# A change to a kernel

A Trainium2 kernel in raw Bass. Each change is traced through the code before it is run; then its result is given, and at the end why.

## The inputs

From the reference program:

~~~python
kernel_name = 'mk_early_fusion_embed_d1_tok_img768_r4_0c78fc'
~~~

The reference program's inputs, by name, type and shape:

~~~text
x: float32 [32, 64, 64, 3]
x_txt: int32 [32, 77]
itok_BS_0_99: int32 [32, 77]
itok_BS_1_36498: int32 [32, 77]
itok_BS_0_2047: int32 [32, 77]
fside_BS_concept_values: float32 [32, 77]
mask_BS_f1_0: float32 [32, 77]
mask_BS_i2_0: int32 [32, 77]
L0_tok_W: float32 [768, 192]
L0_tok_b: float32 [192]
L0_tok_pos_emb: float32 [16, 192]
L0_txt_concept_emb: float32 [12500, 192]
L0_txt_segment_emb: float32 [3, 192]
L0_txt_w_age: float32 [1, 16]
L0_txt_phi_age: float32 [1, 16]
L0_txt_merge_w: float32 [193, 192]
L0_txt_merge_b: float32 [192]
L0_txt_proj_w: float32 [240, 192]
L0_txt_proj_b: float32 [192]
L0_attn_W_Q: float32 [12, 192, 64]
L0_attn_b_Q: float32 [12, 64]
L0_attn_W_K: float32 [12, 192, 64]
L0_attn_b_K: float32 [12, 64]
L0_attn_W_V: float32 [12, 192, 64]
L0_attn_b_V: float32 [12, 64]
L0_attn_W_O: float32 [12, 64, 192]
L0_attn_b_O: float32 [192]
L0_ffn_ln1_g: float32 [192]
L0_ffn_ln1_b: float32 [192]
L0_ffn_qkv_w: float32 [192, 576]
L0_ffn_proj_w: float32 [192, 192]
L0_ffn_proj_b: float32 [192]
L0_ffn_ln2_g: float32 [192]
L0_ffn_ln2_b: float32 [192]
L0_ffn_gate_w: float32 [192, 8]
L0_ffn_gate_b: float32 [8]
L0_ffn_w1: float32 [8, 192, 768]
L0_ffn_b1: float32 [8, 768]
L0_ffn_w2: float32 [8, 768, 192]
L0_ffn_b2: float32 [8, 192]
~~~

## The kernel

This version passes the check below. Parts that the changes do not touch are left out, as marked.

~~~python
import math
from contextlib import ExitStack
import numpy as np
import concourse.bass as bass
from concourse import mybir
ALU = mybir.AluOpType
ACT = mybir.ActivationFunctionType
AX = mybir.AxisListType
F32 = mybir.dt.float32
I32 = mybir.dt.int32
F32R = mybir.dt.float32r
B, S_TXT, N_PATCH = 32, 77, 16
S = S_TXT + N_PATCH
D = 192
HALF = D // 2
VOCAB, N_SEG, T_EMB, MAX_POS = 12500, 3, 16, 512
HEADS, DH1, DH2 = 12, 64, 16
E, FF = 8, 768
EPS = 1e-5
NEG = -1e30
TT = 112
NT = B * S_TXT // TT
assert NT * TT == B * S_TXT
PEEL = 8
PATCH, IMG = 16, 64
KP = PATCH * PATCH * 3
# ... lines 27 to 29 left out
G = 4
NG = B // G
SL = 96
GT = G * SL
UH = 4
UN = HEADS // UH
PAIRS = HEADS * DH1 // 128
SIXES = 2
TOPK = 2
ROW = D + 2
REGION = -(-(B * S + 128) // 128) * 128
SLOTS = TOPK * B * S
NTILE = -(-SLOTS // 128) + E - 1 + (-(-SLOTS // 128) + E - 1) % 2
W_COLS = 2 * FF + FF // 128 * D + D
SPARE = NTILE - SLOTS // 128 + 1
XS_ROWS = E * REGION + SPARE * 128
Y_ROWS = SLOTS + (E + SPARE) * 128
LP, CJ = 124, 6
NP_ = B * S // (LP * CJ)
ROUTE = 28
ROUTE_SEL = 17
MAGIC = 1.5 * 2.0 ** 23
# ... lines 52 to 54 left out
def at_least(eng, sem, value):
    if not isinstance(value, int) or value > 0:
        eng.wait_ge(sem, value)
class Body:
    def __init__(self, n, i):
        self.n, self.i = n, i
        self.has_a, self.has_b, self.has_c, self.has_n = parts_of(n)
        self.fills, self.units = fills_of(n), units_of(n)
        self.steps = len(self.units) + LAG_PROJ + 2
        self.units_before = count_before(n, i, units_of, 1)
        self.fills_before = count_before(n, i, fills_of, 1) + 2
        self.bank_fills_before = count_before(n, i, fills_of, 2) + 1
    def fill(self, *label):
        k = self.fills.index(label)
        return k % 2, self.fills_before + k, self.bank_fills_before + k // 2
FIRST_FULL, LAST_FULL = 2, NG - 2
NORM_STEP = 4
LAG_T, LAG_PV, LAG_PROJ = 3, 4, 6
def parts_of(n):
    return n < NG, 1 <= n <= NG, n >= 2, n < NG - 1
def count_before(n, i, of, per):
    first = sum(len(of(m)) for m in range(n)) // per
    if isinstance(i, int):
        return first
    each = len(of(n)) // per
    return i * each + (first - n * each)
def units_of(n):
    a, b, _, _ = parts_of(n)
    return [(kind, g, u) for g in range(G) for u in range(UN) for kind, on in (("a", a), ("b", b)) if on]
def posts_of(n, step):
    units, found = units_of(n), []
    for lag in (LAG_PROJ + 1, LAG_PROJ):
        k = step - lag
        if 0 <= k < len(units) and units[k][2] == UN - 1:
            kind, g, _ = units[k]
            if lag == LAG_PROJ:
                found += [("zT", g, 0), ("zT", g, 1)] if kind == "a" else [("z2T", g)]
            else:
                found += [("wo", g)] if kind == "a" else [("pj", g)]
    if parts_of(n)[3] and step == len(units) + 1:
        found += [("nT", 0), ("nT", 1)]
    return found
def front_of(n):
    a, b, c, _ = parts_of(n)
    part = {"q": a, "k": a, "v": a, "yT": b, "q2": b, "k2": b, "v2": b, "h2T": c, "gate": c, "rank": c}
    f = [(w, k) for k in range(PAIRS) for w in ("q", "k")]
    f += [("v", 0, 0), ("v", 0, 1), ("h2T", 0), ("v", 1, 0), ("h2T", 1), ("v", 1, 1), ("yT", 0), ("v", 2, 0), ("yT", 1), ("v", 2, 1),
          ("gate",), ("v", 3, 0), ("q2", 0), ("k2", 0), ("v", 3, 1), ("q2", 1), ("k2", 1), ("v2", 0), ("v2", 1), ("rank",)]
    return [label for label in f if part[label[0]]]
def fills_of(n):
    return front_of(n) + [label for step in range(len(units_of(n)) + LAG_PROJ + 2) for label in posts_of(n, step)]
def program(nc, t, out):
    def dram(name, shape):
        return nc.dram_tensor(name, shape, F32, kind="Internal").ap()
    txt_d = dram("txt_d", [B * S_TXT, D])
    img_d = dram("img_d", [B * N_PATCH, D])
    ord_d = dram("ord_d", [B, S_TXT])
# ... lines 112 to 115 left out
    with ctx:
        scope = [ctx]
        def sb(name, shape, dt=F32):
            return scope[0].enter_context(nc.sbuf_tensor(name, shape, dt))
        def sem(name):
            return ctx.enter_context(nc.semaphore(name))
        banks = [ctx.enter_context(nc.psum_tensor(f"bank{k}", [128, 512], F32)) for k in range(8)]
# ... lines 123 to 147 left out
        earlier = sb("earlier", [SL, SL])
        head_rows = sb("head_rows", [HALF, HEADS // SIXES])
# ... lines 150 to 152 left out
        h_in = sb("h_in", [SL, G, D])
        nT = sb("nT", [HALF + 1, 2, GT])
        v1 = sb("v1", [SL, G, HEADS, DH1 + 1])
        k2bd = sb("k2bd", [HALF, HEADS, G, SL])
        v2 = sb("v2", [SL, G, HEADS, DH2 + 1])
# ... lines 158 to 176 left out
        n0 = sb("n0", [SL, G, D])
# ... lines 178 to 223 left out
        eT = sb("eT", [SL, 2, UH * SL])
# ... lines 225 to 230 left out
        rc = {n: sb(f"rc_{n}", [SL, G]) for n in ("m1", "i1", "m2", "i2", "gap", "ex", "den", "w1", "w2")}
# ... lines 232 to 247 left out
        moe_scope.close()
        s = {n: sem(n) for n in """vco_loaded tokens_loaded sine_rows_loaded text_w_loaded img_loaded
            order_chain order_stored order_loaded img_w_loaded img_sel_ready tok_staged tokT_done tok_ready ids_ready masks_ready arg_chain arg_ready sines_ready
            f1_cols_ready gathered_first gathered_rest ident_ready pool_chain pool_consts attn_pool_consts
            patchT_done patchT_out img_done img_ready img_stored
            f1_ready f1T_done f1T_ready merge_done blend_half merged sines_copied f2T_done f2T_ready feat_done gelu_done seg_chain text_ready
            text_stored0 text_stored1 attn_w_loaded attn_vec_ready qkv_w_loaded weights_split nT_hi
            h_loaded res_ready keep_ready n1pb_ready
            fill_done fill_free0 fill_free1 score_done score_out smax_done shifted exp_done et_done et_out pv_done zinv_done z_out
            r_ready r_stored route gap_ready ex_ready pos_ready rows_copied scattered runsum_ready counts_done tables
            tables_ready tails_stored0 tails_stored1 spare_stored zero_rows_ready attn_end moe_ones
            xt_loaded0 xt_loaded1 xt_loaded2 xt_loaded3 xT_done xT_ready up_done0 up_done1 w1_copied0 w1_copied1 hid_ready0 hid_ready1
            down_done y_biased y_ready y_stored0 y_stored1
            r_loaded0 r_loaded1 r_loaded2 r_loaded3 ya_loaded0 ya_loaded1 ya_loaded2 ya_loaded3 yb_loaded0 yb_loaded1
            last_chain last_out out_stored apart""".split()}
        for e in range(E):
            s[f"expert_loaded{e}"] = sem(f"expert_loaded{e}")
        for k in range(4):
            for n in ("stats", "mv", "var", "rstd", "norm"):
                s[f"ln{k}_{n}"] = sem(f"ln{k}_{n}")
        g_bank, s_bank, t_bank, z_bank = banks[0:2], banks[2:4], banks[4:6], banks[6:8]
        def patch_source(k):
            return t["x"][8 * k:8 * k + 8].rearrange("b (ph i) (pw j) c -> (b ph) pw i (j c)", i=PATCH, j=PATCH)
        def img_loads():
            return [(w_img[:], t["L0_tok_W"].rearrange("(c p) d -> p c d", p=128)),
                    (img_add[0:N_PATCH, :], t["L0_tok_pos_emb"]),
                    (img_add[N_PATCH:N_PATCH + 1, :], t["L0_tok_b"].unsqueeze(0))]
        def text_loads():
            pairs = [(w_merge[:, 0, :], t["L0_txt_merge_w"][0:C1, :]),
                     (w_merge[0:C1 - 1, 1, :], t["L0_txt_merge_w"][C1:D + 1, :]),
                     (w_merge[C1 - 1:C1, 1, :], t["L0_txt_merge_b"].unsqueeze(0)),
                     (w_feat[:, 0, :], t["L0_txt_proj_w"][0:C2, :]),
                     (w_feat[0:C2 - 2, 1, :], t["L0_txt_proj_w"][C2:, :]),
                     (w_feat[C2 - 2:C2 - 1, 1, :], t["L0_txt_proj_b"].unsqueeze(0)),
                     (w_feat[C2 - 1:C2, 1, :], t["L0_txt_proj_b"].unsqueeze(0))]
            pairs += [(seg_rows[:, k, :], t["L0_txt_segment_emb"][k:k + 1, :].broadcast_to([TT, D])) for k in range(N_SEG)]
            return pairs
# ... lines 285 to 301 left out
        def qkv_loads():
            pairs = [(wv[HALF:HALF + 1, 1, :], t["L0_attn_b_V"].rearrange("h e -> (h e)").unsqueeze(0))]
            for c in range(2):
                for to, name in ((wq, "L0_attn_W_Q"), (wk_, "L0_attn_W_K"), (wv, "L0_attn_W_V")):
                    pairs.append((to[0:HALF, c, :].rearrange("p (h e) -> p h e", h=HEADS), t[name][:, c * HALF:(c + 1) * HALF, :].rearrange("h d e -> d h e")))
            return pairs
        def expert_loads(e):
            cols = experts_w[:, e]
            return [(cols[0:HALF, 0:2 * FF].rearrange("p (c f) -> p c f", c=2), t["L0_ffn_w1"][e].rearrange("(c p) f -> p c f", p=HALF)),
                    (cols[HALF:HALF + 1, 0:2 * FF].rearrange("p (c f) -> p c f", c=2), t["L0_ffn_b1"][e:e + 1, :].unsqueeze(1).broadcast_to([1, 2, FF])),
                    (cols[:, 2 * FF:2 * FF + FF // 128 * D].rearrange("p (c d) -> p c d", d=D), t["L0_ffn_w2"][e].rearrange("(c p) d -> p c d", p=128)),
                    (cols[:, W_COLS - D:], t["L0_ffn_b2"][e:e + 1, :].broadcast_to([128, D]))]
        def expert_cols(e, first, count):
            return experts_w[:, bass.ds(e, 1), first:first + count].rearrange("p a b -> p (a b)")
        def text_steps(eng, step, before_drain=None):
            for k in range(PEEL):
                step(k // 2, k % 2)
            with eng.Fori(PEEL // 2, NT // 2) as i:
                for p in range(2):
                    step(i, p)
            for k in range(NT, NT + 6):
                if k == NT + 1 and before_drain:
                    before_drain()
                step(k // 2, k % 2)
        def tile_at(i, p, lag):
            if isinstance(i, int) and not 0 <= 2 * i + p - lag < NT:
                return None
            return i * 2 + (p - lag), (p - lag) % 2
        def attn_bodies(eng, body):
            for n in range(FIRST_FULL + 1):
                body(Body(n, n))
            with eng.Fori(FIRST_FULL + 1, LAST_FULL + 1) as i:
                body(Body(FIRST_FULL, i))
            for n in range(LAST_FULL + 1, NG + 2):
                body(Body(n, n))
        def expert_steps(eng, step):
            for k in range(E):
                step(k // 4, k % 4)
            with eng.Fori(E // 4, NTILE // 4) as i:
                for p in range(4):
                    step(i, p)
            for k in range(NTILE // 4 * 4, NTILE + 2):
                step(k // 4, k % 4)
        def xtile_at(i, p, lag):
            if isinstance(i, int) and not 0 <= 4 * i + p - lag < NTILE:
                return None
            return i * 4 + (p - lag), (p - lag) % 4
        def store_tails(eng, k):
            eng.wait_ge(s["tables_ready"], 1)
            eng.wait_ge(s["zero_rows_ready"], 1)
            for e in range(k, E, 2):
                row = eng.value_load(tail_row[0:1, e:e + 1], min_val=0, max_val=E * REGION - 128)
                eng.dma_start(xs_d[bass.ds(row, 128), :], zero_rows[:, e, :]).then_inc(s[f"tails_stored{k}"], 16)
        def copy_w1(eng, copy, h, i, p):
            if (at := xtile_at(i, p, -1)) is None:
                return
            tile, place = at
            if isinstance(tile, int) and tile < E:
                eng.wait_ge(s[f"expert_loaded{tile}"], 16 * len(expert_loads(tile)))
            now = eng.value_load(tile_expert[0:1, bass.ds(tile, 1)], min_val=0, max_val=E - 1)
            at_least(eng, s[f"up_done{h}"], tile - 1)
            half = slice(h * (FF // 2), (h + 1) * (FF // 2))
            copy(w1_now[:, place % 2, :, half], expert_cols(now, 0, 2 * FF)[0:HALF + 1].rearrange("p (c f) -> p c f", c=2)[:, :, half]).then_inc(s[f"w1_copied{h}"], 1)
        def half_count(i, p, lag):
            return i * 2 + (p - lag) // 2
        def evacuated(eng, b, *label):
            bank, _, before = b.fill(*label)
            eng.wait_ge(s[f"fill_free{bank}"], before + 1)
        def filled(eng, b, *label):
            bank, before, _ = b.fill(*label)
            eng.wait_ge(s["fill_done"], before + 1)
            return g_bank[bank], s[f"fill_free{bank}"]
        def wait_apart(eng, sem, value):
            at_least(eng, sem, value)
            if not isinstance(value, int):
                eng.sem_inc(s["apart"], 1)
# ... lines 378 to 380 left out
            def flat_tokens(a):
                return a.rearrange("b s -> (b s)").rearrange("(n k) -> n k", k=TT)
# ... lines 383 to 404 left out
            def load_h(g):
                at_least(sp, s["ln0_norm"], g * G)
                at_least(sp, s["res_ready"], g)
                sp.dma_start(h_in[0:N_PATCH, :, :], img_d.rearrange("(b s) d -> s b d", s=N_PATCH)[:, bass.ds(g * G, G), :]).then_inc(s["h_loaded"], 16)
                sp.dma_start(h_in[N_PATCH:S, :, :], txt_d.rearrange("(b s) d -> s b d", s=S_TXT)[:, bass.ds(g * G, G), :]).then_inc(s["h_loaded"], 16)
            def store_text(i, p):
                if (at := tile_at(i, p, 5)) is not None:
                    tile, par = at
                    sp.wait_ge(s["text_ready"], tile + 1)
                    sp.dma_start(txt_d[bass.ds(tile * TT, TT), :], txt_h[:, par, :]).then_inc(s[f"text_stored{par}"], 16)
            def load_first_group():
                sp.wait_ge(s["img_stored"], 64)
                for par in range(2):
                    sp.wait_ge(s[f"text_stored{par}"], 16 * (NT // 2 - 3))
                sp.wait_ge(s["attn_pool_consts"], 1)
                load_h(0)
# ... lines 421 to 423 left out
            def body(b):
                if b.has_n:
                    load_h(b.i + 1)
                if b.has_b:
                    g = b.i - 1
                    sp.wait_ge(s["r_ready"], (g + 1) * G)
                    sp.dma_start(r_d.rearrange("(b s) d -> s b d", s=S)[:, bass.ds(g * G, G), :], h_keep[0:S, :, :]).then_inc(s["r_stored"], 16)
# ... lines 431 to 434 left out
            def load_expert(e):
                for to, of in expert_loads(e):
                    sp.dma_start(to, of).then_inc(s[f"expert_loaded{e}"], 16)
            load_expert(0)
            load_expert(1)
            def pieces(a, k):
                return a.rearrange("(p j) d -> p j d", p=LP)[:, k * CJ:(k + 1) * CJ, :]
# ... lines 442 to 445 left out
            def load_tile(tile, place):
                row = sp.value_load(tile_row[0:1, bass.ds(tile, 1)], min_val=0, max_val=XS_ROWS - 128)
                sp.dma_start(xt[:, place, :], xs_d[bass.ds(row, 128), :]).then_inc(s[f"xt_loaded{place}"], 16)
            for k in range(2):
                load_tile(k, k)
            def load_ahead(i, p):
                if (at := xtile_at(i, p, -2)) is not None:
                    at_least(sp, s[f"y_stored{p % 2}"], half_count(i, p, 0) * 16)
                    load_tile(*at)
                if isinstance(i, int) and 4 * i + p + 2 < E:
                    load_expert(4 * i + p + 2)
# ... lines 457 to 470 left out
        def _(pool):
            links = [0]
            def link(ins):
                links[0] += 1
                ins.then_inc(s["pool_chain"], 1)
                pool.wait_ge(s["pool_chain"], links[0])
# ... lines 477 to 536 left out
            link(pool.memset(v1[:, :, :, DH1:DH1 + 1], 1.0))
            pool.memset(v2[:, :, :, DH2:DH2 + 1], 1.0).then_inc(s["attn_pool_consts"], 1)
            def power(k, g):
                pool.wait_ge(s[f"ln{k}_var"], g + 1)
                pool.tensor_tensor(lns[k]["rstd"][:], lns[k]["var"][:], neg_half[:], ALU.pow).then_inc(s[f"ln{k}_rstd"], 1)
            def next_residual(g):
                at_least(pool, s["ln1_norm"], g * G)
                at_least(pool, s["keep_ready"], g)
                pool.wait_ge(s["h_loaded"], (g + 1) * 32)
                pool.tensor_tensor(h_res[:], h_in[:], bo_row[:].unsqueeze(1).broadcast_to([SL, G, D]), ALU.add).then_inc(s["res_ready"], 1)
            power(0, 0)
            pool.wait_ge(s["attn_w_loaded"], 16 * len(attn_loads()))
# ... lines 549 to 552 left out
            def shift(b, k):
                if 0 <= k < len(b.units):
                    at = k % 4
                    pool.wait_ge(s["smax_done"], b.units_before + k + 1)
                    pool.tensor_tensor(score[:, at], score[:, at], smax[:, at].unsqueeze(2).broadcast_to([SL, UH, SL]),
                                       ALU.subtract).then_inc(s["shifted"], 1)
            def scatter(b, k):
                if b.has_c and k < TOPK * G:
                    g, choice = k // TOPK, k % TOPK
                    if k == 0:
                        pool.wait_ge(s["pos_ready"], b.i - 1)
                        wait_apart(pool, s["rows_copied"], b.i - 1)
                    pool.indirect_dma_start(out=xs_d, out_offset=bass.IndirectOffsetOnAxis(ap=posi[0:S, choice, g:g + 1], axis=0),
                                            in_=rows[0:S, choice, g, :], in_offset=None).then_inc(s["scattered"], 16)
            def residual_row(b, step):
                for label in posts_of(b.n, step):
                    if label[0] == "pj":
                        g = label[1]
                        evacuated(pool, b, "pj", g)
                        pool.tensor_tensor(h_keep[:, g], x2[:, g], h_keep[:, g], ALU.add).then_inc(s["r_ready"], 1)
            def body(b):
                for step in range(b.steps + 1):
                    if b.has_n and step == NORM_STEP + 1:
                        power(0, b.i + 1)
                    shift(b, step)
                    scatter(b, step)
                    residual_row(b, step - 1)
                if b.has_a:
                    power(1, b.i)
                if b.has_b:
                    power(3, b.i - 1)
                if b.has_a:
                    power(2, b.i)
                    evacuated(pool, b, "wo", G - 1)
                    if b.has_b:
                        wait_apart(pool, s["r_stored"], b.i * 16)
                    pool.tensor_copy(h_keep[:], h_res[:]).then_inc(s["keep_ready"], 1)
                    pool.tensor_tensor(n1_pb[:], n1[:], pb_row[:].unsqueeze(1).broadcast_to([SL, G, D]), ALU.add).then_inc(s["n1pb_ready"], 1)
                if b.has_b:
                    pool.wait_ge(s["ln3_norm"], b.i * G)
                    wait_apart(pool, s["scattered"], (b.i - 1) * (16 * TOPK * G))
                    pool.tensor_copy(rows[:, 1, :, 0:D], rows[:, 0, :, 0:D]).then_inc(s["rows_copied"], 1)
                if b.has_n:
                    next_residual(b.i + 1)
            attn_bodies(pool, body)
            def scatter_rows(i, p):
                if (at := xtile_at(i, p, 1)) is not None:
                    tile, place = at
                    wait_apart(pool, s["y_ready"], tile + 1)
                    pool.indirect_dma_start(out=y_d, out_offset=bass.IndirectOffsetOnAxis(ap=xt[:, place, D:D + 1].bitcast(I32), axis=0),
                                            in_=y_row[:, place % 2, :], in_offset=None).then_inc(s[f"y_stored{place % 2}"], 16)
            expert_steps(pool, scatter_rows)
        @block.scalar
        def _(act):
# ... lines 607 to 613 left out
            for k in range(4):
                for h in range(2):
                    act.wait_ge(s["patchT_done"], 2 * k + h + 1)
                    at_least(act, s["img_done"], k - 1)
                    act.copy(patchT[:, k % 2, 3 * h:3 * h + 3, :].rearrange("p a b -> p (a b)"), t_bank[h][:, 0:384]).then_inc(s["patchT_out"], 1)
                act.wait_ge(s["img_done"], k + 1)
                act.copy(img_h[:, k, :], banks[2 + k % 2][:, 0:D]).then_inc(s["img_ready"], 1)
            act.wait_ge(s["arg_ready"], 1)
            act.activation(turns[:], arg[:], ACT.Sin).then_inc(s["sines_ready"], 1)
            act.wait_ge(s["sines_ready"], 1)
            def text(i, p):
                if (at := tile_at(i, p, 0)) is not None:
# ... lines 626 to 633 left out
                    at_least(act, s["merged"], tile - 1)
                    act.copy(f1[:, par, :], f1all[:, bass.ds(tile, 1), :].rearrange("p a b -> p (a b)")).then_inc(s["f1_ready"], 1)
                    at_least(act, s["f2T_done"], tile - 1)
                    act.copy(f2[:, par, D:F2W - 2], turns[:, bass.ds(tile, 1), :].rearrange("p a b -> p (a b)")).then_inc(s["sines_copied"], 1)
                if (at := tile_at(i, p, 4)) is not None:
                    tile, par = at
# ... lines 640 to 642 left out
            def copy_nT(bank, pair):
                return act.copy(nT[0:HALF].bitcast(F32R)[:, :, pair * 2 * SL:(pair + 1) * 2 * SL].rearrange("p c (g t) -> p c g t", g=2),
                                bank[0:HALF, 0:4 * SL].rearrange("p (g c t) -> p c g t", g=2, c=2))
            def first_nT():
                act.wait_ge(s["attn_pool_consts"], 1)
                for pair in range(2):
                    act.wait_ge(s["fill_done"], pair + 1)
                    copy_nT(g_bank[pair], pair).then_inc(s["nT_hi"], 1)
            text_steps(act, text, first_nT)
            act.wait_ge(s["attn_vec_ready"], 1)
            for par in range(2):
                act.wait_ge(s[f"text_stored{par}"], 16 * (NT // 2))
            def body(b):
                for label in front_of(b.n):
                    what, k = label[0], label[-1]
                    if what == "q":
                        bank, free = filled(act, b, *label)
                        act.activation(qT[:, k, :], bank[:, 0:GT], ACT.Identity, bias=bq[:, k:k + 1], scale=DH1 ** -0.5).then_inc(free, 1)
                    elif what == "k":
                        bank, free = filled(act, b, *label)
                        for j in range(2):
                            ins = act.activation(kbd[64 * j:64 * j + 64, k, :, j, :], bank[64 * j:64 * j + 64, 0:GT].rearrange("p (g t) -> p g t", g=G),
                                                 ACT.Identity, bias=bk[64 * j:64 * j + 64, k:k + 1])
                        ins.then_inc(free, 1)
                    elif what == "v":
                        bank, free = filled(act, b, *label)
                        act.copy(v1[:, label[1], 6 * k:6 * k + 6, 0:DH1], bank[0:SL, 0:6 * DH1].rearrange("p (h e) -> p h e", h=6)).then_inc(free, 1)
                    elif what == "q2":
                        bank, free = filled(act, b, *label)
                        act.mul(q2T[:, k, :], bank[0:HALF, 0:GT], DH2 ** -0.5).then_inc(free, 1)
                    elif what == "k2":
                        bank, free = filled(act, b, *label)
                        for j in range(HEADS // SIXES):
                            ins = act.mul(k2bd[:, k * (HEADS // SIXES) + j].rearrange("p g t -> p (g t)"), bank[0:HALF, 0:GT], head_rows[:, j:j + 1])
                        ins.then_inc(free, 1)
                    elif what == "v2":
                        bank, free = filled(act, b, *label)
                        act.copy(v2[:, 2 * k:2 * k + 2, :, 0:DH2].rearrange("p g h e -> p (g h) e"),
                                 bank[0:SL, 0:2 * D].rearrange("p (h e) -> p h e", e=DH2)).then_inc(free, 1)
                if b.has_c:
                    act.wait_ge(s["gap_ready"], b.i - 1)
                    act.activation(rc["ex"][:], rc["gap"][:], ACT.Exp).then_inc(s["ex_ready"], 1)
                for step in range(b.steps):
                    k = step - LAG_T
                    if 0 <= k < len(b.units):
                        act.wait_ge(s["et_done"], b.units_before + k + 1)
                        at_least(act, s["pv_done"], b.units_before + k - 1)
                        act.copy(eT[:, k % 2, :], t_bank[k % 2][0:SL, 0:UH * SL]).then_inc(s["et_out"], 1)
                    k = step - LAG_T + 1
                    if 0 <= k < len(b.units):
                        act.wait_ge(s["shifted"], b.units_before + k + 1)
                        act.activation(score[:, k % 4], score[:, k % 4], ACT.Exp).then_inc(s["exp_done"], 1)
                    for label in posts_of(b.n, step):
                        if label[0] == "zT":
                            bank, free = filled(act, b, *label)
                            act.copy(z1T[:, 3 * label[2]:3 * label[2] + 3, :].rearrange("p a b -> p (a b)"), bank[:, 0:3 * SL]).then_inc(free, 1)
                        if label[0] == "z2T":
                            bank, free = filled(act, b, *label)
                            act.copy(z2T[:].rearrange("p a b -> p (a b)"), bank[0:HALF, 0:2 * SL]).then_inc(free, 1)
                        if label[0] == "nT":
                            bank, free = filled(act, b, *label)
                            copy_nT(bank, label[1]).then_inc(s["nT_hi"], 1)
            attn_bodies(act, body)
            store_tails(act, 1)
            act.wait_ge(s["attn_end"], 1)
            act.wait_ge(s["r_stored"], 16 * NG)
            def expert(i, p):
                tile = i * 4 + p
                copy_w1(act, act.copy, 1, i, p)
                if xtile_at(i, p, 0) is not None:
                    for h in range(2):
                        act.wait_ge(s[f"up_done{h}"], tile + 1)
                        at_least(act, s["down_done"], tile - 1)
                        act.activation(hidT[:, p % 2, h * (FF // 2):(h + 1) * (FF // 2)], banks[2 + h][:, 0:FF // 2], ACT.Gelu).then_inc(s[f"hid_ready{h}"], 1)
# ... lines 717 to 719 left out
        def _(dve):
# ... lines 721 to 742 left out
            def link(ins):
                chain[0] += 1
                ins.then_inc(s["arg_chain"], 1)
                dve.wait_ge(s["arg_chain"], chain[0])
# ... lines 747 to 764 left out
            def text(i, p):
                if (at := tile_at(i, p, 1)) is not None:
                    tile, par = at
                    dve.wait_ge(s["merge_done"], tile + 1)
                    if isinstance(i, int):
                        dve.wait_ge(s["masks_ready"], 2 + N_SEG)
                    dve.tensor_scalar(blend[:, par, :], banks[2 + par][0:TT, 0:D], keep[:, bass.ds(tile, 1), 0], None, ALU.mult).then_inc(s["blend_half"], 1)
                    dve.wait_ge(s["blend_half"], tile + 1)
                    at_least(dve, s["f2T_done"], tile - 1)
                    dve.scalar_tensor_tensor(f2[:, par, 0:D], f1[:, par, 0:D], keep[:, bass.ds(tile, 1), 1], blend[:, par, :], ALU.mult, ALU.add).then_inc(s["merged"], 1)
                if (at := tile_at(i, p, 0)) is not None:
                    tile, par = at
# ... lines 777 to 784 left out
                if (at := tile_at(i, p, 5)) is not None:
# ... lines 786 to 788 left out
                    for k in range(N_SEG):
# ... lines 790 to 793 left out
                        else:
                            ins.then_inc(s["text_ready"], 1)
            def stats_of(k, g, src):
                ln = lns[k]
                for j in range(G):
                    dve.bn_stats(ln["stats"][:, j], src[:, j]).then_inc(s[f"ln{k}_stats"], 1)
                wait_apart(dve, s[f"ln{k}_stats"], (g + 1) * G)
                for j in range(G):
                    dve.bn_aggr(ln["mv"][:, j], ln["stats"][:, j]).then_inc(s[f"ln{k}_mv"], 1)
                dve.wait_ge(s[f"ln{k}_mv"], (g + 1) * G)
                dve.tensor_scalar(ln["var"][:], ln["mv"][:, :, 1], EPS, None, ALU.add).then_inc(s[f"ln{k}_var"], 1)
            def normalise(k, g, dst, src):
                ln = lns[k]
                dve.wait_ge(s[f"ln{k}_rstd"], g + 1)
                for j in range(G):
                    dve.tensor_scalar(dst[:, j], src[:, j], ln["mv"][:, j, 0:1], ln["rstd"][:, j:j + 1], ALU.subtract, ALU.mult).then_inc(s[f"ln{k}_norm"], 1)
            def rest_nT(bank, pair, copies):
                dve.wait_ge(s["nT_hi"], copies)
                at = slice(pair * 2 * SL, (pair + 1) * 2 * SL)
                return dve.tensor_tensor(nT_lo[:].bitcast(F32R)[:, :, at].rearrange("p c (g t) -> p c g t", g=2),
                                         bank[0:HALF, 0:4 * SL].rearrange("p (g c t) -> p c g t", g=2, c=2),
                                         nT[0:HALF, :, at].rearrange("p c (g t) -> p c g t", g=2), ALU.subtract)
            def first_norm():
                dve.wait_ge(s["attn_w_loaded"], 16 * len(attn_loads()))
                dve.tensor_scalar(bq[:], bq[:], DH1 ** -0.5, None, ALU.mult).then_inc(s["attn_vec_ready"], 1)
                dve.wait_ge(s["attn_pool_consts"], 1)
                dve.wait_ge(s["h_loaded"], 32)
                stats_of(0, 0, h_in)
                normalise(0, 0, n0, h_in)
                for pair in range(2):
                    rest_nT(g_bank[pair], pair, pair + 1).then_inc(s[f"fill_free{pair}"], 1)
            text_steps(dve, text, first_norm)
            for par in range(2):
                dve.wait_ge(s[f"text_stored{par}"], 16 * (NT // 2))
            def affine_copy(bank, free, pair, dst, scale, shift):
                for c in range(2):
                    ins = dve.tensor_scalar(dst[:, c, pair * 2 * SL:(pair + 1) * 2 * SL].rearrange("p (g t) -> p g t", g=2),
                                            bank[0:HALF, 0:4 * SL].rearrange("p (g c t) -> p c g t", g=2, c=2)[:, c],
                                            scale[:, c:c + 1], shift[:, c:c + 1], ALU.mult, ALU.add)
                ins.then_inc(free, 1)
            wide3 = [SL, G, E]
            def bc(a):
                return a.unsqueeze(2).broadcast_to(wide3)
            def route(b):
                g, n = b.i - 2, [0]
                def link(ins):
                    n[0] += 1
                    ins.then_inc(s["route"], 1)
                    dve.wait_ge(s["route"], g * ROUTE + n[0])
                bank, free = filled(dve, b, "gate")
                ends = from_end[:].unsqueeze(1).broadcast_to(wide3)
                dve.tensor_tensor(rt["logit"][:], bank[0:SL, 0:G * E].rearrange("p (g e) -> p g e", g=G), gb_row[:].unsqueeze(1).broadcast_to(wide3), ALU.add).then_inc(free, 1)
                evacuated(dve, b, "gate")
                link(dve.tensor_reduce(rc["m1"][:], rt["logit"][:], AX.X, ALU.max))
                link(dve.tensor_tensor(rt["eq"][:], rt["logit"][:], bc(rc["m1"][:]), ALU.is_equal))
                link(dve.tensor_tensor(rt["mark"][:], rt["eq"][:], ends, ALU.mult))
                link(dve.tensor_reduce(rc["i1"][:], rt["mark"][:], AX.X, ALU.max))
                link(dve.tensor_tensor(rt["pick1"][:], bc(rc["i1"][:]), ends, ALU.is_equal))
                link(dve.scalar_tensor_tensor(rt["rest"][:], rt["pick1"][:], NEG, rt["logit"][:], ALU.mult, ALU.add))
                link(dve.tensor_reduce(rc["m2"][:], rt["rest"][:], AX.X, ALU.max))
                dve.tensor_tensor(rc["gap"][:], rc["m2"][:], rc["m1"][:], ALU.subtract).then_inc(s["gap_ready"], 1)
                link(dve.tensor_tensor(rt["eq"][:], rt["rest"][:], bc(rc["m2"][:]), ALU.is_equal))
                link(dve.tensor_tensor(rt["mark"][:], rt["eq"][:], ends, ALU.mult))
                link(dve.tensor_reduce(rc["i2"][:], rt["mark"][:], AX.X, ALU.max))
                link(dve.tensor_tensor(rt["pick2"][:], bc(rc["i2"][:]), ends, ALU.is_equal))
                link(dve.tensor_tensor(rt["sel"][:], rt["pick1"][:], rt["pick2"][:], ALU.add))
                link(dve.tensor_copy(rt["before"][:, 0], runsum[:]))
                for j in range(1, G):
                    link(dve.tensor_tensor(rt["before"][:, j], rt["before"][:, j - 1], rt["sel"][:, j - 1], ALU.add))
                link(dve.tensor_tensor(runsum[:], rt["before"][:, G - 1], rt["sel"][:, G - 1], ALU.add))
                dve.wait_ge(s["ex_ready"], g + 1)
                link(dve.tensor_scalar(rc["den"][:], rc["ex"][:], 1.0, None, ALU.add))
                link(dve.reciprocal(rc["w1"][:], rc["den"][:]))
                link(dve.tensor_tensor(rc["w2"][:], rc["ex"][:], rc["w1"][:], ALU.mult))
                at_least(dve, s["scattered"], g * (16 * TOPK * G))
                link(dve.tensor_copy(rows[:, 0, :, D + 1], rc["w1"][:]))
                link(dve.tensor_copy(rows[:, 1, :, D + 1], rc["w2"][:]))
                link(dve.tensor_copy(rows[:, :, :, D].bitcast(I32), dest0[:]))
                link(dve.tensor_scalar(dest0[:], dest0[:], float(G * S), None, ALU.add))
                bank, free = filled(dve, b, "rank")
                dve.tensor_tensor(rt["pos"][:], bank[0:SL, 0:G * E].rearrange("p (g e) -> p g e", g=G), base_row[0:SL].unsqueeze(1).broadcast_to(wide3), ALU.add).then_inc(free, 1)
                evacuated(dve, b, "rank")
                for k, pick in enumerate(("pick1", "pick2")):
                    link(dve.tensor_tensor(rt["at"][:], rt["pos"][:], rt[pick][:], ALU.mult))
                    link(dve.tensor_reduce(posf[:, k], rt["at"][:], AX.X, ALU.add))
                dve.tensor_copy(posi[:], posf[:]).then_inc(s["pos_ready"], 1)
                assert n[0] == ROUTE, n[0]
            def body(b):
                if b.has_c:
                    for pair in range(2):
                        affine_copy(*filled(dve, b, "h2T", pair), pair, h2T, g2col, b2col)
                if b.has_b:
                    for pair in range(2):
                        affine_copy(*filled(dve, b, "yT", pair), pair, yT, g1col, b1col)
                if b.has_c:
                    route(b)
                for step in range(b.steps):
                    if b.has_n and step == NORM_STEP:
                        dve.wait_ge(s["h_loaded"], (b.i + 2) * 32)
                        stats_of(0, b.i + 1, h_in)
                    if b.has_n and step == NORM_STEP + 3:
                        normalise(0, b.i + 1, n0, h_in)
                    k = step
                    if 0 <= k < len(b.units):
                        kind, g, u = b.units[k]
                        dve.wait_ge(s["score_done"], b.units_before + k + 1)
                        at_least(dve, s["et_done"], b.units_before + k - 3)
                        dve.tensor_tensor(score[:, k % 4].rearrange("p a b -> p (a b)"), s_bank[k % 2][0:SL, 0:UH * SL],
                                          (causal if kind == "a" else padded)[:].rearrange("p a b -> p (a b)"), ALU.add).then_inc(s["score_out"], 1)
                        dve.wait_ge(s["score_out"], b.units_before + k + 1)
                        dve.tensor_reduce(smax[:, k % 4], score[:, k % 4], AX.X, ALU.max).then_inc(s["smax_done"], 1)
                    k = step - LAG_PV
                    if 0 <= k < len(b.units):
# ... lines 907 to 912 left out
                        dst = (z1 if kind == "a" else z2)[:, g % 2, u * UH * w:(u + 1) * UH * w].rearrange("p (h e) -> p h e", h=UH)
                        dve.tensor_tensor(dst, z[:, :, 0:w], zinv[:, k % 2].unsqueeze(2).broadcast_to([SL, UH, w]), ALU.mult).then_inc(s["z_out"], 1)
                    for label in posts_of(b.n, step):
                        if label[0] == "wo":
                            g = label[1]
                            bank, free = filled(dve, b, *label)
                            if g == 0:
                                dve.wait_ge(s["res_ready"], b.i + 1)
                            dve.tensor_tensor(h_res[:, g], bank[0:SL, 0:D], h_res[:, g], ALU.add).then_inc(free, 1)
                        if label[0] == "pj":
                            g = label[1]
                            bank, free = filled(dve, b, *label)
                            if g == 0:
                                dve.wait_ge(s["n1pb_ready"], b.i)
                                at_least(dve, s["r_ready"], (b.i - 1) * G)
                            dve.tensor_tensor(x2[:, g], bank[0:SL, 0:D], n1_pb[:, g], ALU.add).then_inc(free, 1)
                        if label[0] == "nT":
                            bank, free = filled(dve, b, *label)
                            rest_nT(bank, label[1], (b.i + 1) * 2 + label[1] + 1).then_inc(free, 1)
                if b.has_a:
                    evacuated(dve, b, "wo", G - 1)
# ... lines 934 to 950 left out
            def link(ins):
                links[0] += 1
                ins.then_inc(s["tables"], 1)
                dve.wait_ge(s["tables"], links[0])
            link(dve.memset(tb["one"][:], 1.0))
            dve.wait_ge(s["counts_done"], 1)
            link(dve.tensor_copy(counts[:], s_bank[0][:, 0:E]))
            link(dve.tensor_tensor(tail_row[:], counts[0:1, :], base_row[0:1, :], ALU.add))
# ... lines 959 to 978 left out
            def features(tile, par):
                dve.wait_ge(s["xT_done"], tile + 1)
                at_least(dve, s["up_done1"], tile - 1)
                for c in range(2):
                    ins = dve.tensor_scalar(xT[0:HALF, par, c, :], banks[par][0:HALF, c * 128:(c + 1) * 128], g2col[:, c:c + 1], b2col[:, c:c + 1], ALU.mult, ALU.add)
                ins.then_inc(s["xT_ready"], 1)
            features(0, 0)
            copy_w1(dve, dve.tensor_copy, 0, -1, 3)
            def expert(i, p):
                if (at := xtile_at(i, p, -1)) is not None:
                    features(at[0], at[1] % 2)
                copy_w1(dve, dve.tensor_copy, 0, i, p)
                if (at := xtile_at(i, p, 1)) is not None:
                    tile, place = at
                    e = dve.value_load(tile_expert[0:1, bass.ds(tile, 1)], min_val=0, max_val=E - 1)
                    dve.wait_ge(s["down_done"], tile + 1)
                    dve.tensor_tensor(y_raw[:, place % 2, :], banks[6 + place % 2][:, 0:D], expert_cols(e, W_COLS - D, D), ALU.add).then_inc(s["y_biased"], 1)
                    dve.wait_ge(s["y_biased"], tile + 1)
                    at_least(dve, s[f"y_stored{place % 2}"], half_count(i, p, 1) * 16)
                    dve.tensor_scalar(y_row[:, place % 2, :], y_raw[:, place % 2, :], xt[:, place, D + 1:D + 2], None, ALU.mult).then_inc(s["y_ready"], 1)
# ... lines 999 to 1007 left out
        def _(pe):
# ... lines 1009 to 1062 left out
            def turn_pair(bank, src, pair):
                for j in range(2):
                    for c in range(2):
                        ins = pe.transpose(bank[0:HALF, (2 * j + c) * SL:(2 * j + c + 1) * SL], src[:, 2 * pair + j, c * HALF:(c + 1) * HALF], ident[0:SL, 0:SL])
                return ins
            def in_parts(to, products, first, last):
                for k, (a, b) in enumerate(products):
                    ins = pe.matmul(to, a.bitcast(F32R), b.bitcast(F32R), start=first and k == 0, stop=last and k == len(products) - 1)
                return ins
            def first_turns():
                pe.wait_ge(s["f1T_ready"], NT)
                pe.wait_ge(s["ln0_norm"], G)
                for pair in range(2):
                    turn_pair(g_bank[pair], n0, pair).then_inc(s["fill_done"], 1)
# ... lines 1077 to 1082 left out
            def open_fill(b, *label, reads=()):
                bank, _, before = b.fill(*label)
                pe.wait_ge(s[f"fill_free{bank}"], before)
                others = [other for other in reads if b.fill(*other)[0] != bank]
                if others:
                    evacuated(pe, b, *others[-1])
                return g_bank[bank]
            def body(b):
                for label in front_of(b.n):
# ... lines 1092 to 1134 left out
                    else:
                        pe.wait_ge(s["route"], (b.i - 2) * ROUTE + ROUTE_SEL)
                        bank = open_fill(b, *label)
                        pe.matmul(bank[0:SL, 0:G * E], earlier[:], rt["sel"][:].rearrange("p a b -> p (a b)"), start=True, stop=False)
                        ins = pe.matmul(bank[0:SL, 0:G * E], ones_first[:, 0:SL], rt["before"][:].rearrange("p a b -> p (a b)"), start=False, stop=True)
                    ins.then_inc(s["fill_done"], 1)
                for step in range(b.steps):
                    k = step
                    if k < len(b.units):
# ... lines 1144 to 1146 left out
                                evacuated(pe, b, *(("v2", last) if b.has_b else ("v", G - 1, last)))
                        at_least(pe, s["score_out"], b.units_before + k - 1)
                        bank = s_bank[k % 2]
                        if kind == "a":
                            for j in range(2):
                                c = 2 * u + j
                                ins = pe.matmul(bank[0:SL, j * 2 * SL:(j + 1) * 2 * SL], qT[:, c, g * SL:(g + 1) * SL],
                                                kbd[:, c, g].rearrange("p a b -> p (a b)"), start=True, stop=True)
                        else:
                            for c in range(SIXES):
                                first, end = max(u * UH, c * 6), min((u + 1) * UH, (c + 1) * 6)
                                if first < end:
                                    ins = pe.matmul(bank[0:SL, (first - u * UH) * SL:(end - u * UH) * SL], q2T[:, c, g * SL:(g + 1) * SL],
                                                    k2bd[:, first:end, g, :], start=True, stop=True)
                        ins.then_inc(s["score_done"], 1)
                    k = step - LAG_T
                    if 0 <= k < len(b.units):
                        pe.wait_ge(s["exp_done"], b.units_before + k + 1)
                        at_least(pe, s["et_out"], b.units_before + k - 1)
# ... lines 1166 to 1177 left out
                    for label in posts_of(b.n, step):
# ... lines 1179 to 1195 left out
                        else:
                            for c in range(2):
                                ins = pe.matmul(bank[0:SL, 0:D], z2T[:, c, :], wp2[:, c, :], start=c == 0, stop=c == 1)
                        ins.then_inc(s["fill_done"], 1)
            attn_bodies(pe, body)
            pe.wait_ge(s["route"], NG * ROUTE)
            pe.matmul(s_bank[0][:, 0:E], ones_first[:], runsum[:], start=True, stop=True).then_inc(s["counts_done"], 1)
            pe.wait_ge(s["moe_ones"], 2)
            def turn_rows(tile, place, loads):
                pe.wait_ge(s[f"xt_loaded{place}"], loads * 16)
                at_least(pe, s["xT_ready"], tile - 1)
                for c in range(2):
                    ins = pe.transpose(banks[place % 2][0:HALF, c * 128:(c + 1) * 128], xt[:, place, c * HALF:(c + 1) * HALF], ident[:])
                ins.then_inc(s["xT_done"], 1)
# ... lines 1210 to 1236 left out
_INS = """x x_txt itok_BS_0_99 itok_BS_1_36498 itok_BS_0_2047 fside_BS_concept_values mask_BS_f1_0 mask_BS_i2_0 L0_tok_W L0_tok_b
# ... lines 1238 to 1241 left out
def kernel(**inputs):
# ... lines 1243 to 1248 left out
    def give(name, a):
        arrays[f"in_{name}"] = a
        args[name] = nc.dram_tensor(f"in_{name}", a.shape, _mybir.dt.from_np(a.dtype), kind="ExternalInput").ap()
# ... lines 1252 to 1258 left out
    out = nc.dram_tensor("out_0", (B, S, D), _mybir.dt.float32, kind="ExternalOutput").ap()
# ... lines 1260 to 1263 left out
~~~

## The check

Each version is built for the chip and then run in the instruction-level simulator with its race detector on. The run must end, and the outputs must be finite and agree with the reference within bounds. A version can fail by a data race, a semaphore race, a deadlock, NaN or inf, wrong values, a read of memory that it has not written, or a refusal by the build. The simulator fills memory that was never written with NaN and refuses most reads of bytes that still belong to an earlier tile.

## Change 1, to the kernel above

~~~diff
--- before.py
+++ after.py
@@ -68,7 +68,7 @@
         k = self.fills.index(label)
         return k % 2, self.fills_before + k, self.bank_fills_before + k // 2
 FIRST_FULL, LAST_FULL = 2, NG - 2
-NORM_STEP = 4
+SHARE = 3
 LAG_T, LAG_PV, LAG_PROJ = 3, 4, 6
 def parts_of(n):
     return n < NG, 1 <= n <= NG, n >= 2, n < NG - 1
@@ -99,7 +99,7 @@
     part = {"q": a, "k": a, "v": a, "yT": b, "q2": b, "k2": b, "v2": b, "h2T": c, "gate": c, "rank": c}
     f = [(w, k) for k in range(PAIRS) for w in ("q", "k")]
     f += [("v", 0, 0), ("v", 0, 1), ("h2T", 0), ("v", 1, 0), ("h2T", 1), ("v", 1, 1), ("yT", 0), ("v", 2, 0), ("yT", 1), ("v", 2, 1),
-          ("gate",), ("v", 3, 0), ("q2", 0), ("k2", 0), ("v", 3, 1), ("q2", 1), ("k2", 1), ("v2", 0), ("v2", 1), ("rank",)]
+          ("gate",), ("v", 3, 0), ("q2", 0), ("k2", 0), ("v", 3, 1), ("q2", 1), ("rank",), ("k2", 1), ("v2", 0), ("v2", 1)]
     return [label for label in f if part[label[0]]]
 def fills_of(n):
     return front_of(n) + [label for step in range(len(units_of(n)) + LAG_PROJ + 2) for label in posts_of(n, step)]
@@ -254,7 +254,7 @@
             text_stored0 text_stored1 attn_w_loaded attn_vec_ready qkv_w_loaded weights_split nT_hi
             h_loaded res_ready keep_ready n1pb_ready
             fill_done fill_free0 fill_free1 score_done score_out smax_done shifted exp_done et_done et_out pv_done zinv_done z_out
-            r_ready r_stored route gap_ready ex_ready pos_ready rows_copied scattered runsum_ready counts_done tables
+            r_ready r_stored route gap_ready ex_ready k2_shared pos_ready rows_copied scattered runsum_ready counts_done tables
             tables_ready tails_stored0 tails_stored1 spare_stored zero_rows_ready attn_end moe_ones
             xt_loaded0 xt_loaded1 xt_loaded2 xt_loaded3 xT_done xT_ready up_done0 up_done1 w1_copied0 w1_copied1 hid_ready0 hid_ready1
             down_done y_biased y_ready y_stored0 y_stored1
@@ -571,9 +571,9 @@
                         evacuated(pool, b, "pj", g)
                         pool.tensor_tensor(h_keep[:, g], x2[:, g], h_keep[:, g], ALU.add).then_inc(s["r_ready"], 1)
             def body(b):
+                if b.has_n:
+                    power(0, b.i + 1)
                 for step in range(b.steps + 1):
-                    if b.has_n and step == NORM_STEP + 1:
-                        power(0, b.i + 1)
                     shift(b, step)
                     scatter(b, step)
                     residual_row(b, step - 1)
@@ -655,6 +655,9 @@
             def body(b):
                 for label in front_of(b.n):
                     what, k = label[0], label[-1]
+                    if label == (("q2", 1) if b.has_b else ("rank",)) and b.has_c:
+                        act.wait_ge(s["gap_ready"], b.i - 1)
+                        act.activation(rc["ex"][:], rc["gap"][:], ACT.Exp).then_inc(s["ex_ready"], 1)
                     if what == "q":
                         bank, free = filled(act, b, *label)
                         act.activation(qT[:, k, :], bank[:, 0:GT], ACT.Identity, bias=bq[:, k:k + 1], scale=DH1 ** -0.5).then_inc(free, 1)
@@ -672,16 +675,15 @@
                         act.mul(q2T[:, k, :], bank[0:HALF, 0:GT], DH2 ** -0.5).then_inc(free, 1)
                     elif what == "k2":
                         bank, free = filled(act, b, *label)
-                        for j in range(HEADS // SIXES):
+                        for j in range(SHARE):
+                            if j == SHARE - 1:
+                                act.wait_ge(s["k2_shared"], (b.i - 1) * SIXES + k + 1)
                             ins = act.mul(k2bd[:, k * (HEADS // SIXES) + j].rearrange("p g t -> p (g t)"), bank[0:HALF, 0:GT], head_rows[:, j:j + 1])
                         ins.then_inc(free, 1)
                     elif what == "v2":
                         bank, free = filled(act, b, *label)
                         act.copy(v2[:, 2 * k:2 * k + 2, :, 0:DH2].rearrange("p g h e -> p (g h) e"),
                                  bank[0:SL, 0:2 * D].rearrange("p (h e) -> p h e", e=DH2)).then_inc(free, 1)
-                if b.has_c:
-                    act.wait_ge(s["gap_ready"], b.i - 1)
-                    act.activation(rc["ex"][:], rc["gap"][:], ACT.Exp).then_inc(s["ex_ready"], 1)
                 for step in range(b.steps):
                     k = step - LAG_T
                     if 0 <= k < len(b.units):
@@ -834,6 +836,12 @@
             wide3 = [SL, G, E]
             def bc(a):
                 return a.unsqueeze(2).broadcast_to(wide3)
+            def share_k2(b, k):
+                if b.has_b:
+                    bank, _ = filled(dve, b, "k2", k)
+                    for j in range(SHARE, HEADS // SIXES):
+                        ins = dve.tensor_scalar(k2bd[:, k * (HEADS // SIXES) + j].rearrange("p g t -> p (g t)"), bank[0:HALF, 0:GT], head_rows[:, j:j + 1], None, ALU.mult)
+                    ins.then_inc(s["k2_shared"], 1)
             def route(b):
                 g, n = b.i - 2, [0]
                 def link(ins):
@@ -861,6 +869,7 @@
                 for j in range(1, G):
                     link(dve.tensor_tensor(rt["before"][:, j], rt["before"][:, j - 1], rt["sel"][:, j - 1], ALU.add))
                 link(dve.tensor_tensor(runsum[:], rt["before"][:, G - 1], rt["sel"][:, G - 1], ALU.add))
+                share_k2(b, 0)
                 dve.wait_ge(s["ex_ready"], g + 1)
                 link(dve.tensor_scalar(rc["den"][:], rc["ex"][:], 1.0, None, ALU.add))
                 link(dve.reciprocal(rc["w1"][:], rc["den"][:]))
@@ -877,8 +886,14 @@
                     link(dve.tensor_tensor(rt["at"][:], rt["pos"][:], rt[pick][:], ALU.mult))
                     link(dve.tensor_reduce(posf[:, k], rt["at"][:], AX.X, ALU.add))
                 dve.tensor_copy(posi[:], posf[:]).then_inc(s["pos_ready"], 1)
+                share_k2(b, 1)
                 assert n[0] == ROUTE, n[0]
             def body(b):
+                if b.has_n:
+                    dve.wait_ge(s["h_loaded"], (b.i + 2) * 32)
+                    stats_of(0, b.i + 1, h_in)
+                    dve.wait_ge(s["fill_done"], b.fills_before)
+                    normalise(0, b.i + 1, n0, h_in)
                 if b.has_c:
                     for pair in range(2):
                         affine_copy(*filled(dve, b, "h2T", pair), pair, h2T, g2col, b2col)
@@ -887,12 +902,10 @@
                         affine_copy(*filled(dve, b, "yT", pair), pair, yT, g1col, b1col)
                 if b.has_c:
                     route(b)
+                else:
+                    for k in range(SIXES):
+                        share_k2(b, k)
                 for step in range(b.steps):
-                    if b.has_n and step == NORM_STEP:
-                        dve.wait_ge(s["h_loaded"], (b.i + 2) * 32)
-                        stats_of(0, b.i + 1, h_in)
-                    if b.has_n and step == NORM_STEP + 3:
-                        normalise(0, b.i + 1, n0, h_in)
                     k = step
                     if 0 <= k < len(b.units):
                         kind, g, u = b.units[k]
~~~

### Trace

1. Hunks in order.
- `NORM_STEP` is replaced by `SHARE = 3`.
- `("rank",)` moves ahead of `("k2", 1)`, `("v2", 0)`, `("v2", 1)`; their `g_bank` parities change.
- New semaphore `k2_shared`.
- Pool: `power(0, b.i + 1)` moves to the top of `body`; `ln0_var`, `ln0_rstd`.
- ACT: the Exp of `rc["gap"]` moves into the front loop, before `("q2", 1)` or `("rank",)`; `gap_ready`, `ex_ready`.
- ACT k2: heads j = 0..2 only, with a `k2_shared` wait before j = 2; the old Exp block goes.
- DVE: new `share_k2` reads the k2 bank, writes `k2bd` heads j = 3..5, increments `k2_shared`.
- `share_k2(b, 0)` and `share_k2(b, 1)` inside `route`, or in the `else` branch when `has_c` is false.
- DVE: `stats_of(0, ..)` and `normalise(0, ..)` move to the top of `body`, with a new `fill_done` wait; `h_in`, `n0`.

2. Fill numbering. PAIRS = 6, so q/k fills are 0..11. Full body: v00 12, v01 13, h2T0 14, v10 15, h2T1 16, v11 17, yT0 18, v20 19, yT1 20, v21 21, gate 22, v30 23, q2_0 24, k2_0 25, v31 26, q2_1 27, rank 28, k2_1 29, v2_0 30, v2_1 31. The fill count per body is unchanged, so `fills_before` and `bank_fills_before` hold. Banks still alternate by `k % 2`. The last front fill is now v2_1, freed by ACT as before.

3. Layer norm 0 at the top of the body: can it deadlock? Body 0: DVE waits `h_loaded` ≥ 64. SP's `load_h(1)` needs `ln0_norm` ≥ 4 (from `first_norm`) and `res_ready` ≥ 1. In `body`, `next_residual(b.i + 1)` yields only the later counts, so the first must come from the left-out lines between `power(0, 0)` and the pool's `body`, ahead of body 0. Body i: `load_h(i + 1)` needs `res_ready` ≥ i + 1, given at the end of pool body i − 1, which does not depend on DVE body i. The SP's `r_d` store of body i − 1 waits for `r_ready`, also from body i − 1. Pool's `power(0, i + 1)` waits `ln0_var` ≥ i + 2, produced by DVE at the top of its body i. No cycle forms. The last such body is n = 6 (`has_n` is n < 7).

4. Overwrite of `n0`. `normalise` writes `n0`, which PE transposes for the previous group in the nT fills. The added `dve.wait_ge(s["fill_done"], b.fills_before)` covers every fill of earlier bodies; body 0 has value 2, the two `first_turns` fills. So the overwrite of `n0` is ordered. The PE side of the nT posts is left out, and the data is ready earlier than before. `mv` and `var` reuse is ordered by the DVE `ln0_rstd` wait of the previous group and the `ln0_stats`, `ln0_mv` waits.

5. Exp move and the route chain: is there a cycle? ACT waits `gap_ready` ≥ i − 1 before fill 27. DVE gives it after gate fill 22, which needs bank 0 freed from yT1 (20), done by DVE itself earlier. DVE then runs `share_k2(b, 0)`, waiting for fill 25, which needs v30 (23) freed by ACT. ACT at k2_0 waits `k2_shared` ≥ (i − 1)·2 + 1; for i = 2 that is 3, after two increments in body 1. DVE supplies it without needing ACT beyond fill 23/24. ACT then frees 25, handles v31, runs Exp, and DVE passes `ex_ready`. Rank (28) needs `route` ≥ g·28 + 17, already reached, and bank 0 freed from v31. k2_1 (29) needs q2_1 freed. DVE finishes the rank part, then `share_k2(b, 1)`. Body 9 has only h2T, gate, rank: Exp fires at `("rank",)`, and `share_k2` does nothing as `has_b` is false. Body 1 has no `has_c`, so the `else` branch gives counts 1 and 2. The chain runs through without deadlock.

6. Bank release. ACT's j = 2 instruction starts after `k2_shared`, so `ins.then_inc(free, 1)` comes after the DVE's reads have finished. PE's refill waits on that `fill_free`, and the score matmuls on `k2bd` follow an `evacuated` wait on v2, later in ACT order. The write-after-read on `k2bd` against the previous body's score matmuls is covered by `filled(dve, b, "k2", k)`, since matmuls complete in program order and that fill comes later. The slices j = 0..2 and 3..5 are disjoint.

7. Concurrent reads of the k2 bank. Body 1: fills without h2T/gate/rank put k2_0 at index 22, bank 0. ACT does `filled(act, b, "k2", 0)`, a wait on `fill_done`, then issues `act.mul(.., bank[0:HALF, 0:GT], head_rows[:, j:j + 1])` for j = 0 and 1 with no further wait. DVE does `filled(dve, b, "k2", k)`, the same `fill_done` value, then three `tensor_scalar` reads of `bank[0:HALF, 0:GT]`. Does anything order ACT j = 0, 1 against the DVE reads? The `k2_shared` wait stands only at `j == SHARE - 1`, and DVE waits on nothing from ACT. Both cover partitions 0..95, three quadrants, columns 0..383 of the same bank. The Trainium skill, "PSUM — Partial Sum Buffer", states that two different engines on one bank × quadrant at once raise `PSUM_COLLISION`, ScalarE read with VectorE read included, and that colliding readers mostly get wrong data. Earlier shared use differs: `rest_nT` waits `nT_hi` until ACT's copy of that bank has ended. Here the two readers are released by one semaphore value and are unordered in every body with `has_b`, n = 1..8, for both k.

8. Operand legality. The new `tensor_scalar` has one PSUM input, an SBUF pointer scalar `head_rows[:, j:j + 1]` of shape [96, 1] with j ≤ 5 inside its 6 columns, and an fp32 SBUF output of 384 elements from `(g t)`. `head_rows` is set up by left-out lines; by body 1 the DVE has passed `attn_pool_consts` and `attn_w_loaded`. One semaphore is added. The `k2_shared` wait sits next to no other wait on its instruction.

9. Weighing. The waits of steps 3 to 6 close, and no deadlock is found. The unordered ACT and DVE reads of one PSUM bank in step 7 are present on every schedule as a missing order, first in body 1 at k2_0, where DVE is idle and waits on the same fill. The doubt is whether the detector flags a read against a read; if it does not, the values are correct and the version passes. The forecast is a PSUM bank conflict reported as a data race.

Verdict before the run: it fails with a data race (chance of passing: 36 in 100).

### Result

The version failed with a data race.

~~~text
PsumBankConflict: PSUM bank conflict (core 0): Activation READ(bank0) and the earlier DVE READ(bank0) both use PSUM bank 0, partitions 0-31, and nothing orders them: the earlier instruction is DVE instruction #309 and engine Activation is only synchronized with DVE instructions through #306.
Prior Instruction I-3825 : DVE TensorScalarPtr out=[dt.float32@k2bd_set+1920:[[4608, 96], [1, 384]]] in=[dt.float32@bank0_set:[[512, 96], [1, 384]], dt.float32@head_rows_set+5:[[6, 96], [1, 1]]] op0=AluOpType.mult reverse0=False op1=AluOpType.bypass reverse1=False apply_transpose=False is_tensor_scalar_addr=False is_scalar_tensor_tensor=False is_tensor_tensor_scan=False negate_second_output=False  update:S[k2_shared]++1
Current Instruction I-1787 : ACT Activation wait:S[fill_done]>=59 out=[dt.float32@k2bd_set:[[4608, 96], [1, 384]]] in=[dt.float32@bank0_set:[[512, 96], [1, 384]], 0, dt.float32@head_rows_set:[[6, 96], [1, 1]], 0] func=ActivationFunctionType.Identity 
~~~

## Trying a fix

Step 7 found this: the current ACT read of `bank0`, released by `fill_done` at 59, is body 1's j = 0; DVE #309 is j = 5. ACT knows DVE only through #306. `k2_shared` must precede every ACT read, for both k; ACT already frees the bank last.

~~~diff
--- before.py
+++ after.py
@@ -676,7 +676,6 @@
                     elif what == "k2":
                         bank, free = filled(act, b, *label)
+                        act.wait_ge(s["k2_shared"], (b.i - 1) * SIXES + k + 1)
                         for j in range(SHARE):
-                            if j == SHARE - 1:
-                                act.wait_ge(s["k2_shared"], (b.i - 1) * SIXES + k + 1)
                             ins = act.mul(k2bd[:, k * (HEADS // SIXES) + j].rearrange("p g t -> p (g t)"), bank[0:HALF, 0:GT], head_rows[:, j:j + 1])
                         ins.then_inc(free, 1)
~~~

The semaphore increment is on DVE's last read, so all three DVE reads precede all three ACT reads, and the bank is still freed afterwards. ACT already needed this count before j = 2, and j = 0 and 1 signalled nothing, so no new deadlock arises. Two waits now stand together, as `et_done` and `pv_done` do. The remaining risk is a fault hidden in the moved norm or `rank` fill, partly resting on left-out lines. Chance of passing: 87 in 100.

The patched version passed the check.

The pass confirms that one `k2_shared` wait ahead of all three ACT reads orders both engines on the k2 bank, for both k; it was not run on a chip. The patch cures the fault and keeps the three-and-three split. It gives up the overlap of ACT's j = 0 and 1 with `route` and the DVE reads. "`k2_shared` must precede every ACT read" is too strong: ACT reading first, with DVE waiting, would also order them.

## Why change 1 failed

The rule comes from the Trainium skill, "PSUM — Partial Sum Buffer": two engines on one bank × quadrant at once collide, two reads included, with an error status and wrong data. The checker applies it, and a chip would likely collide as well (not run). Before the change, ScalarE alone read the k2 fills, so its own instruction order and the `fill_free` increment on its last read protected the bank.

The trace in hindsight. Step 7 decided it and holds. The result settles step 9's doubt, since the detector flags a read against a read. Step 3 rested on left-out pool lines for the first `res_ready` count, and steps 4, 5, 6 and 8 rested partly on left-out TensorE and set-up lines. The patched version keeps the moved norm, the moved Exp, the rank order and `share_k2`, and passes with all of them together. No second fault showed.

To carry over. When the evacuation of one PSUM bank is split between ScalarE and VectorE, check that a semaphore orders every read of one engine against every read of the other on that bank × quadrant. A wait before only the last instruction protects the release of the bank and leaves the earlier reads unordered.
